# A change to a kernel

A Trainium2 kernel in raw Bass. Each change is traced through the code before it is run; then its result is given, and at the end why.

## The inputs

The reference program's inputs, by name, type and shape:

~~~text
x: float32 [2, 1024, 256]
ctx_1024: float32 [2, 77, 256]
mask_Bx1xS2_bk0: bool [2, 1, 77]
mask_BxSxS2_ik0: int32 [2, 1024, 77]
g_xattn: float32 [2]
g_ffn: float32 [2]
L0_xattn_W_out: float32 [256, 256]
L0_xattn_scale: float32 []
L0_xattn_log_C: float32 []
L0_ffn_router_w: float32 [8, 256]
L0_ffn_w1: float32 [256, 3072]
L0_ffn_w2: float32 [3072, 256]
L1_xattn_W_kv: float32 [256, 512]
L1_xattn_b_kv: float32 [512]
L1_xattn_W_q: float32 [256, 256]
L1_xattn_b_q: float32 [256]
L1_xattn_W_o: float32 [256, 256]
L1_xattn_b_o: float32 [256]
L1_ffn_U1: float32 [256, 64]
L1_ffn_V1: float32 [64, 1024]
L1_ffn_b1: float32 [1024]
L1_ffn_U2: float32 [1024, 64]
L1_ffn_V2: float32 [64, 256]
L1_ffn_b2: float32 [256]
~~~

## The kernel

This version passes the check below. Parts that the changes do not touch are left out, as marked.

~~~python
from contextlib import ExitStack
import numpy as np
import concourse.bass as bass
from concourse import mybir
F32 = mybir.dt.float32
F32R = mybir.dt.float32r
BF16 = mybir.dt.bfloat16
I32 = mybir.dt.int32
U8 = mybir.dt.uint8
ALU = mybir.AluOpType
ACT = mybir.ActivationFunctionType
AX = mybir.AxisListType
P = 128
B, S, E = 2, 1024, 256
H, DH = 16, 16
KEYS = 77
G = 2
# ... lines 18 to 25 left out
NT = T // P
NB = S // T
BL = B * NB
# ... lines 29 to 40 left out
EPS = 1e-5
# ... lines 42 to 62 left out
def flamingo(nc, x, ctx_rows, ctx_t, mask0, mask1, gates, logc, scale0, w_out_t, router_t, w1, w2, wk, wv, bk, bv,
             wq, bq, wo, bo, u1, v1, b1, u2, v2, b2, consts, out):
    stack = ExitStack()
    with stack:
        def sb(name, shape, dt=F32):
            return stack.enter_context(nc.sbuf_tensor(name, shape, dt))
        def sem(name):
            return stack.enter_context(nc.semaphore(name))
        cst = sb("cst", [P, C_MINUS])
        ident, same2, same8 = cst[:, 0:P], cst[:, C_SAME2:C_SAME8], cst[:, C_SAME8:C_HEAD]
        head_of_feature, rank_of_expert = cst[:, C_HEAD:C_RANK], cst[:, C_RANK:C_SUM2]
        sum2, sum8, spread_head = cst[:, C_SUM2:C_SUM8], cst[:, C_SUM8:C_SPREAD], cst[:, C_SPREAD:C_MINUS]
        minus_head = sb("minus_head", [32, G, ROWS], F32R)
        rows_of_key = sb("rows_of_key", [KEYS, ROWS], BF16)
        ident_b = sb("ident_b", [P, P], BF16)
        minus_half, eps_sb = sb("minus_half", [P, NT]), sb("eps_sb", [P, NT])
        unit_raw = sb("unit_raw", [P, 2, KE + UC, UW])
        unit_h, unit_l = sb("unit_h", [P, 2, KE + UC, UW], F32R), sb("unit_l", [P, 2, KE + UC, UW], F32R)
        rt_raw, rth, rtl = sb("rt_raw", [P, KE, NX]), sb("rth", [P, KE, NX], F32R), sb("rtl", [P, KE, NX], F32R)
        w_out_sb, wo_sb = sb("w_out_sb", [P, KE, E]), sb("wo_sb", [P, KE, E])
        wqh, wql = sb("wqh", [P, KE, E], F32R), sb("wql", [P, KE, E], F32R)
        u1_sb, u2_sb, v2_sb = sb("u1_sb", [P, KE, RANK]), sb("u2_sb", [P, NF, RANK]), sb("v2_sb", [P, E])
        v1h, v1l = sb("v1h", [P, NF * P], F32R), sb("v1l", [P, NF * P], F32R)
        bk_sb, bq_sb, b1_sb = sb("bk_sb", [P, G]), sb("bq_sb", [P, G]), sb("b1_sb", [P, NF])
        bo_rows, b2_rows = sb("bo_rows", [P, E]), sb("b2_rows", [P, E])
        gate_raw, gate = sb("gate_raw", [P, 4]), sb("gate", [P, 4])
        cap, scale_raw, scale_q = sb("cap", [P, 3]), sb("scale_raw", [P, 1]), sb("scale_q", [P, 1])
        cT = sb("cT", [P, B, KE, KEYS])
        kh, kl = sb("kh", [P, 2 * B, G, KEYS], F32R), sb("kl", [P, 2 * B, G, KEYS], F32R)
        ctx_wide_flat = sb("ctx_wide", [P, T])
        ctx_wide = ctx_wide_flat[:, 0:KE * (P + RL)].rearrange("p (k n) -> p k n", k=KE)
        mask0_sb = sb("mask0_sb", [P, B, 2], U8)
        ebias = sb("ebias", [P, B, 2])
        mbias = sb("mbias", [P, BL * NT, KEYS], BF16)
        mbT = sb("mbT", [KEYS, B * S], BF16)
        kdh, kdl = sb("kdh", [P, B, G, ROWS], F32R), sb("kdl", [P, B, G, ROWS], F32R)
        vd = sb("vd", [P, 2 * B, 2, E])
        xs = sb("xs", [P, BL * NT, E])
        xn = sb("xn", [P, 2, NT, E])
        xTh, xTl = sb("xTh", [P, BL, KE, T], F32R), sb("xTl", [P, BL, KE, T], F32R)
        bstat, mv = sb("bstat", [P, NT, 6]), sb("mv", [P, NT, 2])
        veps, rstd = sb("veps", [P, NT]), sb("rstd", [P, NT])
        work = sb("work", [P, CG, T])
        pr, gl = work[:], work[:, 0:4, :]
        ur, hf = work[:, 0:4, :], work[:, 4:8, :]
        wide = unit_raw[:].rearrange("p s k n -> p (s k n)")
        mask1_sb = wide[:, 0:BL * NT * KEYS].bitcast(I32).rearrange("p (t n) -> p t n", n=KEYS)
        v1_raw = wide[:, 0:NF * P]
        wq_raw = wide[:, 3 * T:4 * T].rearrange("p (k n) -> p k n", k=KE)
        wide = xs[:, 2 * NT:, :].rearrange("p t n -> p (t n)")
        minus_raw, key_raw = wide[0:32, 0:G * ROWS], wide[0:KEYS, G * ROWS:(G + 1) * ROWS]
        th = sb("th", [P, 2, T])
        qq = th
        lg = ctx_wide_flat
        at, inv_sb = sb("at", [P, G, T]), sb("inv_sb", [P, P])
        wk_sb, wv_sb = (xn[:, 1, g * KE:(g + 1) * KE, :] for g in range(G))
        split = sb("split", [P, 2, 2, G, T], F32R)
# ... lines 120 to 122 left out
        mx, mxl, mxs = sb("mx", [P, NT, H]), sb("mxl", [P, NT, H]), sb("mxs", [P, NT, 2, H])
        mxT = sb("mxT", [32, 2, T], F32R)
        AT = BL * NT
        route_sb = sb("route_sb", [P, 6, AT, NX])
# ... lines 127 to 129 left out
        rone = sb("rone", [P, 8, AT])
        comb, comb_now = sb("comb", [P, UNITS, AT]), sb("comb_now", [P, 2, AT])
        bank = stack.enter_context(nc.psum_tensor("bank", [P, 8, 512], F32))
        def tile_of(banks, t):
            return bank[:, banks[t // 2], (t % 2) * E:(t % 2 + 1) * E]
        gates_loaded, gates_ready = sem("gates_loaded"), sem("gates_ready")
        consts_loaded, context_loaded, weights_loaded = sem("consts_loaded"), sem("context_loaded"), sem("weights_loaded")
        vd_loaded, mask0_loaded, mask1_loaded = sem("vd_loaded"), sem("mask0_loaded"), sem("mask1_loaded")
        v1_loaded, v1_split = sem("v1_loaded"), sem("v1_split")
        x_loaded = [sem(f"x_loaded{i}") for i in range(BL)]
        cleared, ready, pool_ready = sem("cleared"), sem("ready"), sem("pool_ready")
        keys_split, keys_act = sem("keys_split"), sem("keys_act")
        kd_ready, vd_ready = [sem(f"kd_ready{l}") for l in range(2 * B)], sem("vd_ready")
        carried, carried_pool, chain = sem("carried"), sem("carried_pool"), sem("chain")
        kv_done, kv_copied = sem("kv_done"), sem("kv_copied")
        unit_loaded = [sem("unit_loaded0"), sem("unit_loaded1")]
        unit_high, unit_low = sem("unit_high"), sem("unit_low")
        stat, aggr, vare, rstd_done, xn_done = sem("stat"), sem("aggr"), sem("vare"), sem("rstd_done"), sem("xn_done")
        turned, turned_high, turned_low = sem("turned"), sem("turned_high"), sem("turned_low")
        scored = [sem("scored0"), sem("scored1")]
        capped = sem("capped")
        prob = [sem("prob0"), sem("prob1")]
        weighed = [sem("weighed0"), sem("weighed1")]
        spreaded = [sem("spreaded0"), sem("spreaded1")]
        weighed_copied = [sem("weighed_copied0"), sem("weighed_copied1")]
        inverse = [sem("inverse0"), sem("inverse1")]
        normed = [sem("normed0"), sem("normed1")]
        projected = [sem("projected0"), sem("projected1")]
        added = [sem("added0"), sem("added1")]
        routed, logits, logits_turned = sem("routed"), sem("logits"), sem("logits_turned")
        odds, comb_ready = sem("odds"), sem("comb_ready")
        hidden, rectified, squared = sem("hidden"), sem("rectified"), sem("squared")
        high, low, low_late, down, mixed = sem("high"), sem("low"), sem("low_late"), sem("down"), sem("mixed")
        q_done, q_high, q_low = sem("q_done"), sem("q_high"), sem("q_low")
        rowscores, rowmax, rowrest, restmax = sem("rowscores"), sem("rowmax"), sem("rowrest"), sem("restmax")
        split_max, max_turned, max_ready = sem("split_max"), sem("max_turned"), sem("max_ready")
        biased = sem("biased")
        low1, low1_high, low1_low = sem("low1"), sem("low1_high"), sem("low1_low")
        inner, gelu_done, low2, low2_copied = sem("inner"), sem("gelu_done"), sem("low2"), sem("low2_copied")
        ffn_done, res_done = sem("ffn_done"), sem("res_done")
        stored = sem("stored")
# ... lines 171 to 184 left out
        for n, key in enumerate(turns):
            order[key] = n
# ... lines 187 to 199 left out
        norm_at = {key: n for n, key in enumerate(norms)}
        slot = {key: (0 if key[0] % 2 == 0 else 1) for key in norms}
        late = [key for key in norms if key[0] >= 2]
        bias_at = {key: n + 1 for n, key in enumerate(late)}
        def spread_keys(engine, b, l, g):
            for dst, src in ((kdh, kh), (kdl, kl)):
# ... lines 206 to 208 left out
                engine.tensor_tensor(dst[:, b, g, 0:PAIRS * P].rearrange("p (c k h) -> p c k h", c=PAIRS, h=2),
                                     k, heads, ALU.mult).then_inc(kd_ready[l], 1)
                k = src[:, l, g, KM:KEYS].bitcast(F32).unsqueeze(2).to_broadcast([P, KL, HG])
                engine.tensor_tensor(dst[:, b, g, PAIRS * P:ROWS].rearrange("p (k h) -> p k h", h=HG),
                                     k, head_of_feature.unsqueeze(1).to_broadcast([P, KL, HG]),
                                     ALU.mult).then_inc(kd_ready[l], 1)
# ... lines 215 to 279 left out
        def _(pe):
# ... lines 281 to 284 left out
            def turn(s, i, k):
                if (s, i) not in order:
                    return
                pe.wait_ge(xn_done, NT * (norm_at[s, i] + 1))
                n = KE * order[s, i] + k
                if n:
                    pe.wait_ge(turned_low, n)
                if k == 0 and s == 2 and i:
                    pe.wait_ge(*((q_low, G) if i == 1 else (max_ready, i)))
                if k == 0 and s == 3:
                    pe.wait_ge(*((restmax, G * (i + 3) + 1) if i + 3 < BL else (max_ready, BL)))
                for t in range(NT):
                    ins = pe.transpose(bank[:, TURN, t * P:(t + 1) * P],
                                       xn[:, slot[s, i], t, k * P:(k + 1) * P], ident)
                ins.then_inc(turned, 1)
# ... lines 300 to 322 left out
            def weigh(a, i, g):
# ... lines 324 to 326 left out
                if i:
                    pe.wait_ge(normed[a], G * (i - 1) + g + 1)
# ... lines 329 to 357 left out
            def project(a, i):
                if i < 0:
                    return
                w = w_out_sb if a == 0 else wo_sb
                pe.wait_ge(normed[a], G * (i + 1))
                if i:
                    pe.wait_ge(added[a], NT * i)
                if a == 1:
                    pe.wait_ge(restmax, G * min(i + 3, BL))
                for t in range(NT):
                    for g in range(G):
                        ins = pe.matmul(tile_of(PRJ, t), at[:, g, t * P:(t + 1) * P], w[:, g, :],
                                        start=(g == 0), stop=(g == G - 1))
                    if t % 2:
                        ins.then_inc(projected[a], 1)
# ... lines 373 to 395 left out
            def attend0():
                for i in range(BL):
# ... lines 398 to 402 left out
                    turn(0, i + 1, 0)
# ... lines 404 to 411 left out
                    turn(0, i + 1, 1)
# ... lines 413 to 421 left out
                    turn(1, i - 2, 0)
                    scores(0, i, 1, 2)
                    turn(1, i - 2, 1)
                    if i == 0:
                        pe.wait_ge(kv_copied, 4)
                    project(0, i - 1)
# ... lines 428 to 438 left out
            def attend1():
                for i in range(BL):
# ... lines 441 to 443 left out
                    if not last:
                        queries(i + 1, 0)
                    scores(1, i, 0, 2)
                    weigh(1, i - 1, 1)
                    if not last:
                        queries(i + 1, 1)
# ... lines 450 to 455 left out
                    turn(3, i - 2, 0)
                    scores(1, i, 1, 1)
                    scores(1, i, 1, 2)
                    turn(3, i - 2, 1)
                    project(1, i - 1)
# ... lines 461 to 465 left out
                    turn(2, i + 2, 0)
                    scores(1, i, 1, 4)
                    turn(2, i + 2, 1)
            def queries(i, g):
                xT_ready(2, i)
                if g or i:
                    pe.wait_ge(q_low, G * i + g)
                for k in range(KE):
                    gs = slice(g * P, (g + 1) * P)
                    ins = split3(bank[:, TURN, :], wqh[:, k, gs], wql[:, k, gs], xTh[:, i, k, :], xTl[:, i, k, :],
                                 k == 0, k == KE - 1)
                ins.then_inc(q_done, 1)
            def row_scores(i):
# ... lines 479 to 484 left out
                for g in range(G):
                    for t in range(NT):
# ... lines 487 to 489 left out
                        elif i:
# ... lines 491 to 562 left out
            def low_rank_in(i):
                if i >= BL:
                    return
                xT_ready(3, i)
                if i:
                    pe.wait_ge(low1_low, i)
                for k in range(KE):
                    xf = (xTh[:, i, k, :], xTl[:, i, k, :])
                    for m, part in enumerate(xf):
                        ins = pe.matmul(bank[k * RANK:(k + 1) * RANK, DEN[0], :], u1_sb[:, k, :], part.bitcast(F32),
                                        start=(m == 0), stop=(m == 1), skip_group_check=True)
                ins.then_inc(low1, 1)
# ... lines 575 to 586 left out
            def low_rank(i):
                for n in range(NF + 2):
# ... lines 589 to 596 left out
                        split3(bank[:, SC[n % 2], :], v1h[:, ns], v1l[:, ns], ph[:, i % 2, :], pl[:, i % 2, :],
                               True, True).then_inc(inner, 1)
                    if n >= 3 and n % 2:
                        pe.wait_ge(gelu_done, NF * i + n - 1)
                        for j in (n - 3, n - 2):
                            rs = slice(RANK * (j % 2), RANK * (j % 2) + RANK)
                            ins = pe.matmul(bank[rs, OUT[i % 2], :], u2_sb[:, j, :], gl[:, j % 4, :],
                                            start=(j < 2), stop=(j >= NF - 2), skip_group_check=True)
                        ins.then_inc(low2, 1)
                    if n == 3:
# ... lines 607 to 612 stand in the diff
            attend0()
            pe.wait_ge(unit_low, 1)
            pe.wait_ge(prob[0], CG * BL - 1)
            first_product(FIRST, 0)
            weigh(0, BL - 1, 1)
            first_product(FIRST, 1)
            spread(0, BL - 1, 1)
            pe.wait_ge(normed[0], G * BL - 1)
            first_product(FIRST, 2)
            project(0, BL - 1)
            for step in range(SPAN):
# ... lines 624 to 626 left out
                if step in (1, 2):
                    turn(1, BL - 2, step - 1)
                elif step in (3, 4):
                    turn(1, BL - 1, step - 3)
                elif step in (5, 6):
                    route(step - 3)
                elif step == 8:
                    pe.wait_ge(odds, BL)
            with pe.Fori(1, UNITS // 2 - 1) as v:
                for step in range(SPAN):
# ... lines 637 to 665 stand in the diff
            def turned_high_copy(s, i, k):
                if (s, i) not in order:
                    return
                n = KE * order[s, i] + k
                act.wait_ge(turned, n + 1)
                nc.scalar.activation(xTh[:, i, k, :], bank[:, TURN, :], ACT.Copy).then_inc(turned_high, 1)
            def cap_scores(i, n):
                g, c = divmod(n, NC)
                r = rows_of(c)
                act.wait_ge(scored[0], CG * i + n + 1)
# ... lines 676 to 704 left out
            def queries_high(i, g):
                act.wait_ge(q_done, G * i + g + 1)
                nc.scalar.activation(qh[:, i % 2, g, :], bank[:, TURN, :], ACT.Identity,
                                     bias=bq_sb[:, g:g + 1]).then_inc(q_high, 1)
# ... lines 709 to 741 left out
            turned_high_copy(0, 0, 0)
            turned_high_copy(0, 0, 1)
            act.wait_ge(gates_ready, 4)
            act.wait_ge(chain, 1)
            for i in range(BL):
                for n in range(CG):
# ... lines 748 to 753 left out
                    if n in (2, 4):
                        turned_high_copy(0, i + 1, n // 2 - 1)
                    if (i, n) == (BL - 1, 1):
                        route_odds(0)
                    if n in (6, 7):
                        turned_high_copy(1, i - 2, n - 6)
# ... lines 760 to 766 left out
            for step in range(SPAN):
                expert_step(0, FIRST, step)
                if step in (1, 2):
                    turned_high_copy(1, BL - 2, step - 1)
                elif step in (3, 4):
                    turned_high_copy(1, BL - 1, step - 3)
                elif step in (5, 6):
                    route_odds(step - 3)
            with act.Fori(1, UNITS // 2 - 1) as v:
                for step in range(SPAN):
# ... lines 777 to 788 stand in the diff
                for n in range(CG):
                    exponent(1, i, n)
                    if n == 3:
                        copy_weighed(1, i - 1, 1)
                    if n == 8:
                        copy_weighed(1, i, 0)
                    if n in (5, 6):
                        turned_high_copy(3, i - 2, n - 5)
                    if n in (1, 2) and not last:
                        queries_high(i + 1, n - 1)
                    if n == 7 and not last:
# ... lines 800 to 807 stand in the diff
                for n in range(NF):
                    m = NF * i + n
                    act.wait_ge(inner, m + 1)
                    if m >= 4:
                        act.wait_ge(low2, (m - 4) // 2 + 1)
                    nc.scalar.activation(gl[:, n % 4, :], bank[:, SC[n % 2], :], ACT.Gelu_apprx_tanh,
# ... lines 814 to 822 stand in the diff
                n = norm_at[s, i]
                pool.wait_ge(aggr, NT * (n + 1))
                if n:
                    pool.wait_ge(rstd_done, n)
                    pool.wait_ge(xn_done, NT * n)
                nc.gpsimd.tensor_tensor(veps[:], mv[:, :, 1], eps_sb[:], ALU.add).then_inc(vare, 1)
                pool.wait_ge(vare, n + 1)
                nc.gpsimd.tensor_tensor(rstd[:], veps[:], minus_half[:], ALU.pow).then_inc(rstd_done, 1)
            def add_bias(s, i):
                rows = xs[:, i * NT:(i + 1) * NT, :]
                pool.wait_ge(xn_done, NT * (norm_at[s, i] + 1))
                bias = (bo_rows, b2_rows)[s - 2]
                nc.gpsimd.tensor_tensor(rows, rows, bias[:].unsqueeze(1).to_broadcast([P, NT, E]),
                                        ALU.add).then_inc(biased, 1)
            def mask_values(l):
                for b in range(B):
                    main = vd[:, B * l + b, 0, :].rearrange("p (c n) -> p c n", n=32)
                    nc.gpsimd.tensor_tensor(main, main, same2.unsqueeze(1).to_broadcast([P, E // 32, 32]),
                                            ALU.mult).then_inc(vd_ready, 1)
                    rest = vd[:, B * l + b, 1, :].rearrange("p (g n) -> p g n", n=P)
                    nc.gpsimd.tensor_tensor(rest, rest, same8.unsqueeze(1).to_broadcast([P, G, P]),
                                            ALU.mult).then_inc(vd_ready, 1)
            def split_unit(s):
                nc.gpsimd.tensor_copy(unit_h[:, s], unit_raw[:, s]).then_inc(unit_high, 1)
            def hidden_low_late(n):
                pool.wait_ge(high, SPAN * (UNITS // 2 - 1) + n + 1)
                m = hidden_slot(LAST, n)
                nc.gpsimd.tensor_tensor(hl[:, m, :], hf[:, n % 4, :], hh[:, m, :].bitcast(F32),
                                        ALU.subtract).then_inc(low_late, 1)
            def split_unit_low(s):
                nc.gpsimd.tensor_tensor(unit_l[:, s], unit_raw[:, s], unit_h[:, s].bitcast(F32),
                                        ALU.subtract).then_inc(unit_low, 1)
            nc.gpsimd.memset(minus_half[:], -0.5).then_inc(pool_ready, 1)
            nc.gpsimd.memset(eps_sb[:], EPS).then_inc(pool_ready, 1)
            pool.wait_ge(pool_ready, 2)
            rsqrt(0, 0)
            pool.wait_ge(vd_loaded, 64)
            pool.wait_ge(consts_loaded, 16)
            mask_values(0)
            rsqrt(0, 1)
            pool.wait_ge(keys_act, 2)
            for g in range(G):
                spread_keys(nc.gpsimd, 1, 1, g)
            for key in norms[2:]:
                if key == (2, 0):
                    pool.wait_ge(kv_copied, 4)
                    mask_values(1)
                    for b in range(B):
                        pool.wait_ge(scored[0], CG * NB * (b + 1))
                        for g in range(G):
                            spread_keys(nc.gpsimd, b, B + b, g)
                    pool.wait_ge(mask1_loaded, 16 * 14)
                    pool.wait_ge(gates_ready, 4)
                    for n, rows in enumerate((bo_rows, b2_rows)):
                        nc.gpsimd.tensor_scalar(rows[:], rows[:], gate[:, n + 2:n + 3], None,
                                                ALU.mult).then_inc(pool_ready, 1)
                    pool.wait_ge(pool_ready, 4)
                    with pool.Fori(1, UNITS // 2) as v:
                        for s in range(2):
                            pool.wait_ge(unit_loaded[s], v * 32 + 32)
                            pool.wait_ge(down, v * SPAN - (0 if s else SPAN - FREED))
                            pool.sem_inc(carried_pool, 1)
                            split_unit(s)
                            pool.wait_ge(unit_high, v * 2 + (s + 1))
# ... lines 887 to 895 stand in the diff
                    continue
                if key == (2, 1):
                    continue
                rsqrt(*key)
                if key[0] >= 2:
                    add_bias(*key)
                if key == (2, 2):
                    pool.wait_ge(v1_loaded, 32)
                    nc.gpsimd.tensor_copy(v1h[:], v1_raw).then_inc(v1_split, 1)
                    pool.wait_ge(v1_split, 1)
                    nc.gpsimd.tensor_tensor(v1l[:], v1_raw, v1h[:].bitcast(F32), ALU.subtract).then_inc(v1_split, 1)
                if key == (1, 1):
                    for s in range(2):
                        pool.wait_ge(unit_loaded[s], 32)
                        split_unit(s)
                        pool.wait_ge(unit_high, s + 1)
                        split_unit_low(s)
        @block.vector
        def _(dve):
            v = nc.vector
            chained = [0]
            def link(ins):
                chained[0] += 1
                ins.then_inc(chain, 1)
                dve.wait_ge(chain, chained[0])
            def norm(s, i):
                if (s, i) in norm_at:
# ... lines 923 to 928 stand in the diff
                elif s == 2:
                    dve.wait_ge(mixed, 2 * NT + NT * (BL * (UNITS - 2) + ORDER[LAST].index((1, i)) + 1))
                else:
                    dve.wait_ge(added[s // 2], NT * (i + 1))
                if n:
                    dve.wait_ge(aggr, NT * n)
                    dve.wait_ge(rstd_done, n)
                for t in range(NT):
                    v.bn_stats(bstat[:, t, :], xs[:, i * NT + t, :]).then_inc(stat, 1)
                dve.wait_ge(stat, NT * (n + 1))
                if n:
                    dve.wait_ge(xn_done, NT * n)
# ... lines 941 to 946 stand in the diff
                last = [m for m in norms[:n] if slot[m] == slot[s, i]]
                if last:
                    dve.wait_ge(turned, KE * (order[last[-1]] + 1))
                for t in range(NT):
                    v.tensor_scalar(xn[:, slot[s, i], t, :], xs[:, i * NT + t, :], mv[:, t, 0:1], rstd[:, t:t + 1],
                                    ALU.subtract, ALU.mult).then_inc(xn_done, 1)
            def turned_low_part(s, i, k):
                if (s, i) not in order:
                    return
                dve.wait_ge(turned_high, KE * order[s, i] + k + 1)
                v.tensor_tensor(xTl[:, i, k, :], bank[:, TURN, :], xTh[:, i, k, :].bitcast(F32),
                                ALU.subtract).then_inc(turned_low, 1)
# ... lines 959 to 965 left out
            def normalise(a, i, g):
# ... lines 967 to 970 left out
                v.tensor_tensor(at[:, g, :], at[:, g, :], bank[:, DEN[g], :], ALU.mult).then_inc(normed[a], 1)
            def add(a, i):
# ... lines 973 to 976 left out
                for t in range(NT):
                    dve.wait_ge(projected[a], NT // 2 * i + t // 2 + 1)
                    row = xs[:, i * NT + t, :]
                    v.scalar_tensor_tensor(out=row, in0=tile_of(PRJ, t), scalar=gate[:, 2 * a:2 * a + 1], in1=row,
                                           op0=ALU.mult, op1=ALU.add).then_inc(added[a], 1)
            def square(part, n, at_step):
# ... lines 983 to 989 left out
                v.tensor_tensor(hf[:, n % 4, :], bank[:, hidden_bank(part, n), :], ur[:, n % 4, :],
                                ALU.mult).then_inc(squared, 1)
# ... lines 992 to 995 left out
            def choose(t0, t1):
# ... lines 997 to 999 left out
                odd, p, key, one1, one2, w = (route_sb[:, i, tiles] for i in range(6))
# ... lines 1001 to 1003 left out
                link(v.tensor_scalar(w, odd, 1.0, None, ALU.add))
                link(v.reciprocal(p, w))
                link(v.tensor_reduce(m1, p, AX.X, ALU.max))
                link(v.tensor_tensor(key, p, wide_(m1), ALU.is_equal))
                link(v.tensor_tensor(key, key, lower, ALU.mult))
                link(v.tensor_reduce(k1, key, AX.X, ALU.max))
                link(v.tensor_tensor(one1, key, wide_(k1), ALU.is_equal))
                link(v.scalar_tensor_tensor(out=w, in0=one1, scalar=-4.0, in1=p, op0=ALU.mult, op1=ALU.add))
                link(v.tensor_reduce(m2, w, AX.X, ALU.max))
                link(v.tensor_tensor(key, w, wide_(m2), ALU.is_equal))
                link(v.tensor_tensor(key, key, lower, ALU.mult))
                link(v.tensor_reduce(k2, key, AX.X, ALU.max))
                link(v.tensor_tensor(one2, key, wide_(k2), ALU.is_equal))
                link(v.tensor_tensor(one1, one1, one2, ALU.add))
                link(v.scalar_tensor_tensor(out=den, in0=m1, scalar=1e-20, in1=m2, op0=ALU.add, op1=ALU.add))
                link(v.reciprocal(inv, den))
                link(v.tensor_scalar(ginv, inv, gate[:, 1:2], None, ALU.mult))
                link(v.tensor_tensor(w, p, one1, ALU.mult))
                link(v.tensor_tensor(w, w, wide_(ginv), ALU.mult))
# ... lines 1023 to 1034 left out
            def mix(v_, part, pair):
# ... lines 1036 to 1038 left out
                elif pair == 0:
# ... lines 1040 to 1042 left out
                for t in range(NT):
                    tt = i * NT + t
                    v.scalar_tensor_tensor(out=xs[:, tt, :], in0=tile_of(output_banks(part, pair), t),
                                           scalar=comb_now[:, s, tt:tt + 1], in1=xs[:, tt, :],
                                           op0=ALU.mult, op1=ALU.add).then_inc(mixed, 1)
# ... lines 1048 to 1050 left out
            def queries_low(i, g):
                dve.wait_ge(q_high, G * i + g + 1)
                v.scalar_tensor_tensor(out=ql[:, i % 2, g, :], in0=bank[:, TURN, :], scalar=bq_sb[:, g:g + 1],
                                       in1=qh[:, i % 2, g, :].bitcast(F32), op0=ALU.add,
                                       op1=ALU.subtract).then_inc(q_low, 1)
# ... lines 1056 to 1076 left out
            def low_rank_low(i):
                if i >= BL:
                    return
                dve.wait_ge(low1_high, i + 1)
                v.tensor_tensor(pl[:, i % 2, :], bank[:, DEN[0], :], ph[:, i % 2, :].bitcast(F32),
                                ALU.subtract).then_inc(low1_low, 1)
            def result(i):
# ... lines 1084 to 1086 left out
                for t in range(NT):
                    dve.wait_ge(ffn_done, NT // 2 * i + t // 2 + 1)
                    row = xs[:, i * NT + t, :]
                    v.scalar_tensor_tensor(out=row, in0=tile_of(PRJ, t), scalar=gate[:, 3:4], in1=row,
                                           op0=ALU.mult, op1=ALU.add).then_inc(res_done, 1)
# ... lines 1092 to 1096 left out
            def layer1_context():
                for b in range(B):
                    dve.wait_ge(kv_done, b + 1)
                    for g in range(G):
                        link(v.tensor_scalar(k1[:, b, g, :], bank[:, DEN[b], g * 128:g * 128 + KEYS],
                                             bk_sb[:, g:g + 1], None, ALU.add))
                    link(v.tensor_copy(kh[:, B + b], k1[:, b]))
                    v.tensor_tensor(kl[:, B + b], k1[:, b], kh[:, B + b].bitcast(F32),
                                    ALU.subtract).then_inc(kv_copied, 1)
                for b in range(B):
                    dve.wait_ge(kv_done, B + b + 1)
                    link(v.tensor_tensor(vd[:, B + b, 0, :], bank[:, OUT[b], 0:E], bv_rows, ALU.add))
                    v.tensor_tensor(vd[0:RL, B + b, 1, :], bank[0:RL, OUT[b], E:2 * E], bv_rows[0:RL],
# ... lines 1110 to 1121 stand in the diff
                v.tensor_tensor(wql[:], wq_raw, wqh[:].bitcast(F32), ALU.subtract).then_inc(ready, 1)
                v.tensor_tensor(rtl[:], rt_raw[:], rth[:].bitcast(F32), ALU.subtract).then_inc(ready, 1)
            v.memset(mask0_sb[:], 0).then_inc(cleared, 1)
            v.memset(vd[:], 0.0).then_inc(cleared, 1)
            norm_moments(0, 0)
            dve.wait_ge(context_loaded, 16 * B)
            v.tensor_copy(kh[:, 0:B], cT[:]).then_inc(keys_act, 1)
            dve.wait_ge(keys_act, 1)
            v.tensor_tensor(kl[:, 0:B], cT[:], kh[:, 0:B].bitcast(F32), ALU.subtract).then_inc(keys_act, 1)
            normalise_rows(0, 0)
# ... lines 1132 to 1134 left out
            turned_low_part(0, 0, 0)
            spread_keys(v, 0, 0, 1)
            turned_low_part(0, 0, 1)
            dve.wait_ge(gates_ready, 4)
            dve.wait_ge(mask0_loaded, 16 * 2 * B)
            link(v.tensor_scalar(ebias[:], mask0_sb[:], REMOVED, cap[:, 2:3], ALU.mult, ALU.add))
            norm(0, 1)
            for i in range(BL):
                turned_low_part(0, i + 1, 0)
                if i == 0:
                    dve.wait_ge(weights_loaded, 16 * 5)
                    widen(0)
                invert(0, i - 1, 1)
# ... lines 1148 to 1169 stand in the diff
            normalise(0, BL - 1, 1)
            dve.sem_inc(mixed, 2 * NT)
            square(FIRST, 1, 2)
            hidden_low(FIRST, 0, 1)
            prepare_hidden(0, FIRST, 0)
            norm(1, BL - 2)
            for step in range(1, SPAN):
                prepare_hidden(0, FIRST, step)
                if step == 1:
                    add(0, BL - 1)
                if step in (1, 2):
                    turned_low_part(1, BL - 2, step - 1)
                if step == 2:
                    norm(1, BL - 1)
                if step in (3, 4):
                    turned_low_part(1, BL - 1, step - 3)
                elif step == 7:
# ... lines 1187 to 1190 left out
                weights_of_units(v_)
                for step in range(SPAN):
                    prepare_hidden(v_, MIDDLE, step)
                    if step % UC == UC - 1:
                        mix(v_, MIDDLE, step // UC)
            weights_of_units(UNITS // 2 - 1)
            for step in range(SPAN):
                prepare_hidden(UNITS // 2 - 1, LAST, step)
                if step % UC == UC - 1:
# ... lines 1200 to 1217 stand in the diff
                last = i + 1 == BL
                if not last:
                    queries_low(i + 1, 0)
                invert(1, i - 1, 1)
                if not last:
                    queries_low(i + 1, 1)
                normalise(1, i - 1, 1)
                if not last:
                    row_max(i + 1)
                turned_low_part(3, i - 2, 0)
# ... lines 1228 to 1253 stand in the diff
    import concourse.bacc as _bacc
    from concourse import mybir as _mybir
    from concourse.bass_utils import run_bass_kernel_spmd as _run
    a = {k: _np.asarray(v) for k, v in inputs.items()}
    hd = 2 * DH
    w_kv = a["L1_xattn_W_kv"].reshape(E, H, hd)
    b_kv = a["L1_xattn_b_kv"].reshape(H, hd)
    r = _np.arange(P)
    row = _np.arange(ROWS)
# ... lines 1263 to 1318 left out
~~~

## The check

Each version is built for the chip and then run in the instruction-level simulator with its race detector on. The run must end, and the outputs must be finite and agree with the reference within bounds. A version can fail by a data race, a semaphore race, a deadlock, NaN or inf, wrong values, a read of memory that it has not written, or a refusal by the build. The simulator fills memory that was never written with NaN and refuses most reads of bytes that still belong to an earlier tile.

## Change 1, to the kernel above

~~~diff
--- before.py
+++ after.py
@@ -607,6 +607,10 @@
                         low_rank_out(i - 1)
                     if n == 5:
                         low_rank_in(i + 1)
+                    if (i, n) == (0, 4):
+                        project(1, BL - 1)
+                    if i < 2 and n in (6, 8):
+                        turn(3, BL - 2 + i, n // 2 - 3)
             pe.wait_ge(consts_loaded, 16)
             turn(0, 0, 0)
             turn(0, 0, 1)
@@ -637,29 +641,25 @@
                     expert_step(v, MIDDLE, step)
             for step in range(SPAN):
                 expert_step(UNITS // 2 - 1, LAST, step)
-                if step in (9, 10):
-                    turn(2, 0, step - 9)
-                elif step in (11, 12):
-                    queries(0, step - 11)
-                elif step in (13, 14):
-                    turn(2, 1, step - 13)
+                if step in (10, 11):
+                    turn(2, 0, step - 10)
+                elif step in (12, 13):
+                    queries(0, step - 12)
+                elif step in (14, 15):
+                    turn(2, 1, step - 14)
             pe.wait_ge(kd_ready[B], 4 * G)
             pe.wait_ge(kd_ready[B + 1], 4 * G)
             row_scores(0)
             turn_max(0)
             pe.wait_ge(max_ready, 1)
             attend1()
-            turn(3, BL - 2, 0)
-            turn(3, BL - 2, 1)
             weigh(1, BL - 1, 1)
+            pe.wait_ge(normed[1], G * BL - 1)
+            low_rank_in(0)
             spread(1, BL - 1, 1)
-            low_rank_in(0)
-            project(1, BL - 1)
+            pe.wait_ge(v1_split, 2)
             for i in range(BL):
                 low_rank(i)
-                if i == 0:
-                    turn(3, BL - 1, 0)
-                    turn(3, BL - 1, 1)
             low_rank_out(BL - 1)
         @block.scalar
         def _(act):
@@ -777,12 +777,12 @@
                     expert_step(v, MIDDLE, step)
             for step in range(SPAN):
                 expert_step(UNITS // 2 - 1, LAST, step)
-                if step in (9, 10):
-                    turned_high_copy(2, 0, step - 9)
-                elif step in (11, 12):
-                    queries_high(0, step - 11)
-                elif step in (13, 14):
-                    turned_high_copy(2, 1, step - 13)
+                if step in (10, 11):
+                    turned_high_copy(2, 0, step - 10)
+                elif step in (12, 13):
+                    queries_high(0, step - 12)
+                elif step in (14, 15):
+                    turned_high_copy(2, 1, step - 14)
             copy_max(0)
             for i in range(BL):
                 last = i + 1 == BL
@@ -800,8 +800,6 @@
                         copy_max(i + 1)
                     if n >= 8:
                         turned_high_copy(2, i + 2, n - 8)
-            turned_high_copy(3, BL - 2, 0)
-            turned_high_copy(3, BL - 2, 1)
             copy_weighed(1, BL - 1, 1)
             low_rank_high(0)
             for i in range(BL):
@@ -814,9 +812,10 @@
                                          bias=b1_sb[:, n:n + 1]).then_inc(gelu_done, 1)
                     if n == 5:
                         low_rank_high(i + 1)
-                if i == 0:
-                    turned_high_copy(3, BL - 1, 0)
-                    turned_high_copy(3, BL - 1, 1)
+                    if n == 6 and i < 2:
+                        turned_high_copy(3, BL - 2 + i, 0)
+                if i < 2:
+                    turned_high_copy(3, BL - 2 + i, 1)
         @block.gpsimd
         def _(pool):
             def rsqrt(s, i):
@@ -887,9 +886,9 @@
                             split_unit_low(s)
                     for step in range(STEPS, SPAN):
                         hidden_low_late(step)
-                        if step == 8:
+                        if step == 9:
                             rsqrt(2, 0)
-                        elif step == 11:
+                        elif step == 13:
                             rsqrt(2, 1)
                     add_bias(2, 0)
                     add_bias(2, 1)
@@ -923,6 +922,8 @@
                     norm_moments(s, i)
                     normalise_rows(s, i)
             def norm_moments(s, i):
+                if (s, i) not in norm_at:
+                    return
                 n = norm_at[s, i]
                 if s == 0:
                     dve.wait_ge(x_loaded[i], 16)
@@ -941,6 +942,8 @@
                 for t in range(NT):
                     v.bn_aggr(mv[:, t, :], bstat[:, t, :]).then_inc(aggr, 1)
             def normalise_rows(s, i):
+                if (s, i) not in norm_at:
+                    return
                 n = norm_at[s, i]
                 dve.wait_ge(aggr, NT * (n + 1))
                 dve.wait_ge(rstd_done, n + 1)
@@ -1110,12 +1113,13 @@
                                     ALU.add).then_inc(kv_copied, 1)
                     if b + 1 < B:
                         widen(b + 1)
-            def layer1_weights():
+            def layer1_mask():
                 dve.wait_ge(mask1_loaded, 16 * 14)
                 v.tensor_copy(ident_b[:], ident).then_inc(ready, 1)
                 v.tensor_copy(rows_of_key[:], key_raw).then_inc(ready, 1)
                 v.tensor_copy(minus_head[:].rearrange("p g n -> p (g n)"), minus_raw).then_inc(ready, 1)
                 v.tensor_scalar(mbias[:], mask1_sb, 0.0, MASKED, ALU.is_equal, ALU.mult).then_inc(ready, 1)
+            def layer1_weights():
                 v.tensor_copy(rth[:], rt_raw[:]).then_inc(ready, 1)
                 v.tensor_copy(wqh[:], wq_raw).then_inc(ready, 1)
                 dve.wait_ge(ready, 6)
@@ -1148,22 +1152,26 @@
                 if i == 0:
                     layer1_context()
                 turned_low_part(0, i + 1, 1)
+                if i == 0:
+                    layer1_mask()
+                norm_moments(0, i + 2)
                 normalise(0, i - 1, 1)
-                if i == 0:
-                    layer1_weights()
-                norm(0, i + 2)
+                normalise_rows(0, i + 2)
                 turned_low_part(1, i - 2, 0)
                 turned_low_part(1, i - 2, 1)
                 add(0, i - 1)
                 invert(0, i, 0)
+                if i < BL - 1:
+                    norm_moments(1, i - 1)
                 normalise(0, i, 0)
+                if i < BL - 1:
+                    normalise_rows(1, i - 1)
                 if i == 0:
+                    layer1_weights()
                     for b in range(B):
                         dve.wait_ge(kv_done, 2 * B + b + 1)
                         v.tensor_copy(mbT[:, b * S:(b + 1) * S],
                                       bank[0:KEYS, PRJ[b], :].bitcast(BF16)).then_inc(kv_copied, 1)
-                if i < BL - 1:
-                    norm(1, i - 1)
             choose(0, 2 * NT)
             invert(0, BL - 1, 1)
             square(FIRST, 0, 1)
@@ -1200,18 +1208,18 @@
                     mix(UNITS // 2 - 1, LAST, step // UC)
                 if step == 7:
                     norm_moments(2, 0)
-                elif step == 8:
+                elif step == 9:
                     normalise_rows(2, 0)
-                elif step in (9, 10):
-                    turned_low_part(2, 0, step - 9)
-                elif step == 11:
+                elif step in (10, 11):
+                    turned_low_part(2, 0, step - 10)
+                elif step in (12, 13):
+                    queries_low(0, step - 12)
+                elif step in (14, 15):
+                    turned_low_part(2, 1, step - 14)
+                if step == 11:
                     norm_moments(2, 1)
-                    queries_low(0, 0)
-                elif step == 12:
-                    queries_low(0, 1)
+                elif step == 13:
                     normalise_rows(2, 1)
-                elif step in (13, 14):
-                    turned_low_part(2, 1, step - 13)
             row_max(0)
             norm(2, 2)
             for i in range(BL):
@@ -1228,26 +1236,26 @@
                 turned_low_part(3, i - 2, 1)
                 add(1, i - 1)
                 invert(1, i, 0)
+                norm_moments(3, i - 1)
                 normalise(1, i, 0)
                 turned_low_part(2, i + 2, 0)
+                normalise_rows(3, i - 1)
                 turned_low_part(2, i + 2, 1)
-                norm(3, i - 1)
                 norm(2, i + 3)
-            turned_low_part(3, BL - 2, 0)
-            turned_low_part(3, BL - 2, 1)
             invert(1, BL - 1, 1)
+            low_rank_low(0)
             normalise(1, BL - 1, 1)
-            low_rank_low(0)
             add(1, BL - 1)
-            norm(3, BL - 1)
             for i in range(BL):
                 result(i - 1)
                 low_rank_low(i + 1)
+                if i < 2:
+                    turned_low_part(3, BL - 2 + i, 0)
+                    turned_low_part(3, BL - 2 + i, 1)
                 dve.wait_ge(low2, NF // 2 * (i + 1))
                 v.tensor_copy(qq[:, i % 2, :], bank[:, OUT[i % 2], :]).then_inc(low2_copied, 1)
                 if i == 0:
-                    turned_low_part(3, BL - 1, 0)
-                    turned_low_part(3, BL - 1, 1)
+                    norm(3, BL - 1)
             result(BL - 1)
 def kernel(**inputs):
     import numpy as _np
~~~

### Trace

Step 1. Hunks, in order.
- PE `low_rank`: `project(1, BL - 1)` at (0, 4); `turn(3, BL - 2 + i, ·)` at n 6 and 8 for i < 2. PRJ, TURN, `projected`, `turned`.
- PE LAST: turn(2,0), queries(0), turn(2,1) move one step later, to 10..15.
- PE tail: turns of (3,2) and (3,3) and the old project leave; `low_rank_in(0)` goes before `spread(1,3,1)`; waits on `normed[1]` and `v1_split` are added.
- ACT LAST and tail: matching moves.
- Pool: rsqrt(2,0) at 9, rsqrt(2,1) at 13.
- DVE `norm_moments`/`normalise_rows`: early returns.
- DVE: `layer1_weights` split in two; moments and rows separated around `normalise`.
- DVE LAST steps, layer-1 loop and tail reordered.

Step 2. Sizes. `turned_low_part` reads a 512-column bank into a T-wide row, so T = 512, NT = 4, NB = 2, BL = 4. `xTh` has KE chunks of 128 over E = 256, so KE = 2. `range(NF + 2)` with NF = 8 (inferred) contains n = 8. UC and SPAN definitions are left out. `wide[:, 3 * T:4 * T]` fits `unit_raw` if UC = 2 and UW = 256, and 2·BL·UC then gives SPAN = 16. Step 15 therefore exists by that reading.

Step 3. Does the norm order still match `norm_at`? DVE old order: (0,0),(0,1),(0,2),(0,3),(1,0),(1,1),(1,2),(1,3),(2,0),(2,1),(2,2),(2,3),(3,0)...(3,3). In the new loop i = 0 gives (0,2), i = 1 gives (0,3) then (1,0), i = 2 gives (1,1). Layer 1: i = 0 gives (2,3), then (3,0),(3,1),(3,2), and (3,3) in the tail. The order is identical. The early returns are needed for (0,4), (0,5), (1,-1) and (3,-1), and they stand before `norm_at[s, i]`.

Step 4. Can separated moments overwrite `mv` early? `dve.wait_ge(xn_done, NT * n)` and `dve.wait_ge(rstd_done, n)` precede `bn_aggr`. Moments of (1,0) come after rows of (0,3) in program order, so the waits are met. Moments of (3,i-1) need `added[1]` at 4i, which the `add(1, i - 1)` just above supplies.

Step 5. `layer1_mask` gives ready 1..4; `layer1_weights` gives 5..8, now after `normalise(0, 0, 0)`. Its own `wait_ge(ready, 6)` counts 4 + 2 and holds. Could something earlier need ready above 4? Moments of (0,2) wait `x_loaded[2]`, and that load overwrites part of `minus_raw`, which like `key_raw` aliases `xs[:, 2 * NT:]`; those are consumed by ready 3. The load's actual wait, and PE's waits on `ready`, are left out. The data need only 3 for x, 4 for the mask, and 7 for reuse of `unit_raw`. No printed line demands 7 or 8 before normalise(0,0,0). The printed reader of the mask result, mbT, waits `kv_done` after the weights, so it does not block them.

Step 6. LAST, DVE step 9: rows of (2,0) wait for Pool rsqrt(2,0), which follows `hidden_low_late(9)`, which waits for high 10 of the last pair. DVE has already issued prepare_hidden(9). The same pairing stood at step 8 before.
Step 13 is new: Pool rsqrt(2,1) after hidden_low_late(13), with DVE rows of (2,1) at 13. Is there a circle? PE queries(0,1) at 13 wait `q_low` 1, from DVE step 12. ACT queries_high(0,1) follows PE. DVE queries_low(0,1) precedes the rows. PE expert_step(13) formerly also had to finish before DVE could pass step 13, since turned_low_part(2,1,0) stood there. No part needs DVE step 14.
PE step 14 turn(2,1,0) waits `xn_done` from DVE 13 and `q_low` 2 from DVE 13. DVE 14 and 15 then drain each turn after ACT's copy. No circle is seen.

Step 7. rsqrt(2,1) waits aggr of the moments at DVE step 11. These moments wait `mixed` for block 1, unchanged in position, and rstd_done of (2,0), produced by Pool at 9. Closed.

Step 8. `low_rank_in(0)` writes bank DEN[0] before spread(1,3,1). Is DEN[0] still read? normalise(1,3,0) is the last reader, and raises `normed[1]` to 2·3+1 = 7. The new `pe.wait_ge(normed[1], G * BL - 1)` is 7. spread(1,3,1) serves g = 1, whose consumer reads `bank[:, DEN[g], :]`, the other bank.

Step 9. Tail circle test. PE: weigh(1,3,1), low_rank_in(0), spread, low_rank. ACT: copy_weighed(1,3,1), low_rank_high(0). DVE: invert(1,3,1), low_rank_low(0), normalise(1,3,1), add(1,3). low_rank_low needs only `low1_high` 1; spread needs the inverse already given; normalise needs spread. It runs through. `v1_split` 2 comes from Pool at key (2,2), which needs nothing from this tail.

Step 10. low_rank(0) starts before project. Does gelu overwrite probabilities in `work`? gl 0..3 is written after `inner`, issued behind weigh(1,3,1); the Trainium skill says matmuls start and complete in program order, so that increment follows the reads. OUT[0] at n = 3 waits gelu_done 2, and ACT, a strict FIFO, had issued copy_weighed first; normed 7 also requires at for g = 0 to be done.

Step 11. n = 4: project(1,3) waits normed 8, added 12, restmax 8, all reachable. n = 5: low_rank_in(1) waits low1_low 1. DVE: add(1,3), low_rank_low(1), then turned_low_part(3,2,·). ACT gelu 5 asks low2 1 and gelu 6 asks 2, from n = 3 and 5. ACT copies (3,2,0) after gelu 6, PE having turned it at n = 6. PE n = 8 waits for DVE's low part of k = 0, available; ACT copies k = 1 after gelu 7, and DVE subtracts. low2 reaches 4 at n = 9, and DVE copies `qq`.

Step 12. Then norm(3,3): its slot 1 predecessor (3,2) was turned at n = 8. PE i = 1: low_rank_in(2) at n = 5 needs the DVE low parts of (3,2), issued before the low2 wait. turn(3,3) at 6 and 8 needs xn_done from norm(3,3). low_rank_in(3) at i = 2 follows. Turn order (3,2),(3,3) keeps `order`.

Step 13. PRJ: is low_rank_out(0) at i = 1, n = 3 able to overwrite project(1,3)? Its input `qq` is copied by DVE after add(1,3), and the copy raises `low2_copied`. Its exact waits are left out, but a wait on `low2_copied` would order it.

Step 14. No printed fault was found. The riskiest new access is low_rank_in(0) into DEN[0], closed by the `normed[1]` wait at 7. The remaining risk is an unseen wait on `ready` that would make the delayed weights block. The forecast is a pass.

Verdict before the run: it passes the check (chance of passing: 77 in 100).

### Result

The version passed the check.

## Why change 1 passed

A near version failed with a data race:

~~~text
RaceCondition: Single-core race (core 0)
READ(v1h) without proper synchronization with prior op WRITE(v1h) which is Pool instruction #75, but this READ is only synchronized with Pool instructions through #74.
Prior Instruction I-4032 :  PL TensorCopy wait:S[v1_loaded]>=32 out=[dt.float32r@v1h_set:[[1024, 128], [1, 1024]]] in=[dt.float32@unit_raw_set:[[2048, 128], [1, 1024]]]  update:S[v1_split]++1
[cut]
~~~

From that version to this one (the hunks that bear on the fault; 17 others are left out):

~~~diff
--- before.py
+++ after.py
@@ -649,15 +654,11 @@
             pe.wait_ge(max_ready, 1)
             attend1()
-            turn(3, BL - 2, 0)
-            turn(3, BL - 2, 1)
             weigh(1, BL - 1, 1)
+            pe.wait_ge(normed[1], G * BL - 1)
+            low_rank_in(0)
             spread(1, BL - 1, 1)
-            low_rank_in(0)
-            project(1, BL - 1)
+            pe.wait_ge(v1_split, 2)
             for i in range(BL):
                 low_rank(i)
-                if i == 0:
-                    turn(3, BL - 1, 0)
-                    turn(3, BL - 1, 1)
             low_rank_out(BL - 1)
         @block.scalar
@@ -814,9 +813,19 @@
                     if n == 5:
                         low_rank_high(i + 1)
-                if i == 0:
-                    turned_high_copy(3, BL - 1, 0)
-                    turned_high_copy(3, BL - 1, 1)
+                    if n == 6 and i < 2:
+                        turned_high_copy(3, BL - 2 + i, 0)
+                if i < 2:
+                    turned_high_copy(3, BL - 2 + i, 1)
         @block.gpsimd
         def _(pool):
+            def rsqrt(s, i):
+                n = norm_at[s, i]
+                pool.wait_ge(aggr, NT * (n + 1))
+                if n:
+                    pool.wait_ge(rstd_done, n)
+                    pool.wait_ge(xn_done, NT * n)
+                nc.gpsimd.tensor_tensor(veps[:], mv[:, :, 1], eps_sb[:], ALU.add).then_inc(vare, 1)
+                pool.wait_ge(vare, n + 1)
+                nc.gpsimd.tensor_tensor(rstd[:], veps[:], minus_half[:], ALU.pow).then_inc(rstd_done, 1)
             def add_bias(s, i):
                 rows = xs[:, i * NT:(i + 1) * NT, :]
@@ -878,4 +896,5 @@
                 if key == (2, 1):
                     continue
+                rsqrt(*key)
                 if key[0] >= 2:
                     add_bias(*key)
@@ -921,7 +943,8 @@
                     v.bn_aggr(mv[:, t, :], bstat[:, t, :]).then_inc(aggr, 1)
             def normalise_rows(s, i):
+                if (s, i) not in norm_at:
+                    return
                 n = norm_at[s, i]
                 dve.wait_ge(aggr, NT * (n + 1))
-                v.tensor_scalar(rstd[:], mv[:, :, 1], EPS, -0.5, ALU.add, ALU.mult).then_inc(rstd_done, 1)
                 dve.wait_ge(rstd_done, n + 1)
                 last = [m for m in norms[:n] if slot[m] == slot[s, i]]
~~~

The easiest break is `low_rank(0)` reading `v1h` and `v1l`, which Pool writes at key `(2, 2)`. Each of the two Pool instructions increments `v1_split`, and PE's `pe.wait_ge(v1_split, 2)` before the `low_rank` loop covers both.

The near version lacks that wait. Its message names the Pool TensorCopy into `v1h`, instruction #75, and a READ ordered only through #74. That reader is likely `split3(... v1h[:, ns], v1l[:, ns] ...)`, and #74 likely `add_bias(2, 2)`, just before the copy. The rule, from the message, is that a read must be synchronized with its writer, here by a wait that reaches it.

A second tie differs too. In the near version DVE computes `rstd` itself. Here `rsqrt(*key)` runs on Pool, so `rstd_done` for `(2, 3)` comes from an instruction issued after both v1 writes. DVE waits for it, raises `xn_done`, and PE waits for that in `turn(2, 3, ...)`. The kernel before the change prints no PE wait on `v1_split`; that indirect chain protected it, as far as the printed lines show. Here the chain stands beside the explicit wait. No run of a version with only one of the two plus the new tail is shown.

The other risk, `low_rank_in(0)` overwriting `DEN[0]`, is closed by `pe.wait_ge(normed[1], G * BL - 1)`, value 7.

On a chip. No chip run of this version is shown, and a pass in the simulator leaves that open.

The trace in hindsight. The forecast was right. Steps 8 to 12 decided it by closing the reordered tail: 7 for `normed[1]`, 8 for `restmax`, 12 for `added[1]`, and `low2` reaching 4 at n = 9 all recount. Step 9 used `v1_split` only to rule out a hang; no step asked whether `v1h` and `v1l` are written before `low_rank` reads them, which is the near version's fault. Steps 2, 5 and 13 leaned on left-out lines: constants, waits on `ready`, and the waits in `low_rank_out`. The message's 2048 and 1024 agree with `unit_raw` and with NF = 8. The pass settles, in the simulator, the doubt about an unseen wait on `ready`.

To carry over. When a change moves work between engines or reorders a tail, check for each buffer written once by another engine whether the reader waits on that writer directly, or only through a chain the change could cut.
